# A change to a kernel

A Trainium2 kernel in raw Bass. Each change is traced through the code before it is run; then its result is given, and at the end why.

## The inputs

The reference program's inputs, by name, type and shape:

~~~text
L0_attn_x: float32 [4, 1024, 128]
L0_attn_qkv_w: float32 [128, 384]
L0_attn_qkv_b: float32 [384]
L0_attn_out_w: float32 [128, 128]
L0_attn_out_b: float32 [128]
L0_ffn_router_w: float32 [8, 128]
L0_ffn_rg: float32 [8, 128, 512]
L0_ffn_ru: float32 [8, 128, 512]
L0_ffn_rd: float32 [8, 512, 128]
L0_ffn_sg: float32 [128, 1024]
L0_ffn_su: float32 [128, 1024]
L0_ffn_sd: float32 [1024, 128]
L1_attn_ln_gamma: float32 [128]
L1_attn_ln_beta: float32 [128]
L1_attn_Wq: float32 [128, 128]
L1_attn_bq: float32 [128]
L1_attn_Wk: float32 [128, 128]
L1_attn_bk: float32 [128]
L1_attn_Wv: float32 [128, 128]
L1_attn_bv: float32 [128]
L1_attn_Wo: float32 [128, 128]
L1_attn_bo: float32 [128]
L1_attn_mu: float32 [1, 1, 1, 1]
L1_ffn_wqkv: float32 [2, 128, 1536]
L1_ffn_q_scale: float32 [2, 64]
L1_ffn_k_scale: float32 [2, 64]
L1_ffn_wo: float32 [2, 512, 128]
L1_ffn_ln_g: float32 [2, 128]
L1_ffn_ln_b: float32 [2, 128]
L1_ffn_w1: float32 [2, 128, 682]
L1_ffn_b1: float32 [2, 682]
L1_ffn_w2: float32 [2, 341, 128]
L1_ffn_b2: float32 [2, 128]
L2_attn_g: float32 [1]
L2_attn_uv_w: float32 [640, 128]
L2_attn_gamma: float32 [2, 128]
L2_attn_beta: float32 [2, 128]
L2_attn_w_rel: float32 [255]
L2_attn_o_w: float32 [128, 256]
L2_attn_res_scale: float32 [128]
L2_ffn_router_w: float32 [8, 128]
L2_ffn_wg: float32 [8, 128, 512]
L2_ffn_wu: float32 [8, 128, 512]
L2_ffn_wd: float32 [8, 512, 128]
L3_attn_Wq: float32 [128, 128]
L3_attn_Wk: float32 [128, 128]
L3_attn_Wv: float32 [128, 128]
L3_attn_Wb: float32 [16, 128]
L3_attn_Wo: float32 [128, 128]
L3_attn_conv_q: float32 [128, 4]
L3_attn_conv_k: float32 [128, 4]
L3_attn_conv_v: float32 [128, 4]
L3_attn_o_norm_w: float32 [8]
L3_ffn_W1: float32 [128, 512]
L3_ffn_b1: float32 [512]
L3_ffn_quantum_phases: float32 [512]
L3_ffn_quantum_weights_real: float32 [512]
L3_ffn_quantum_weights_imag: float32 [512]
L3_ffn_W2: float32 [512, 128]
L3_ffn_b2: float32 [128]
~~~

## The kernel

This version passes the check below. Parts that the changes do not touch are left out, as marked.

~~~python
from contextlib import ExitStack
import numpy as np
import concourse.bass as bass
from concourse import mybir
F32 = mybir.dt.float32
BF16 = mybir.dt.bfloat16
I32 = mybir.dt.int32
ALU = mybir.AluOpType
ACT = mybir.ActivationFunctionType
AX = mybir.AxisListType.X
NT = 4096
NC = 32
NB = 4
T = 1024
CAP = 640
SLOTS = 8 * CAP
S8 = 8.0 ** -0.5
LAST = "last"
class Signal:
    def __init__(self, sem):
        self.sem, self.n, self.at = sem, 0, {}
    def up(self, key=None, by=1):
        self.n += by
        self.at[key] = self.n
        return self.sem, by
class Rehearsal:
    def then_inc(self, sem, by):
        return self
# ... lines 29 to 35 stand in the diff
        self.op, self.met, self.real = op, met, real
    def wait_ge(self, signal, key=LAST):
        if key is LAST:
            count = signal.n
        else:
            count = signal.at[key] if self.real else signal.at.get(key, 0)
        if self.met.get(signal, 0) < count:
            self.met[signal] = count
            if self.real:
                self.op.wait_ge(signal.sem, count)
class Banks:
    def __init__(self):
        self.of, self.until = {}, {}
    def take(self, e, bank, key, *until):
        for signal, event in self.until.get(bank, ()):
            e.wait_ge(signal, event)
# ... lines 52 to 69 left out
    def sb(self, shape, dt=F32, c=None):
        self.n += 1
        return (c or self.ctx).enter_context(self.nc.sbuf_tensor(f"t{self.n}", shape, dt))
# ... lines 73 to 108 left out
def program(nc, a, out):
    ctx = ExitStack()
    with ctx:
        core = Core(nc, ctx)
        sb, dram, stage, sig = core.sb, core.dram, core.stage, core.sig
        PS = ctx.enter_context(nc.psum_tensor("PS", [128, 8, 512], F32))
        PM, PV, SC = sig("pe_products"), sig("pe_weighted"), sig("pe_scores")
        AC, PW = sig("act_done"), sig("act_weights")
        DV, DG = sig("dve_done"), sig("dve_gated")
        PO = sig("pool_done")
# ... lines 119 to 138 left out
        def norm_dve(e, src, dst, eps, tag, counted=False):
            if not counted:
                for c in range(NC):
                    e.op.bn_stats(stats[:, c, :], src[:, c, :]).then_inc(*DV.up())
                e.wait_ge(DV)
            for c in range(NC):
                e.op.bn_aggr(mv[:, c, :], stats[:, c, :]).then_inc(*DV.up())
# ... lines 146 to 148 left out
            e.op.reciprocal(rs[:], rs[:]).then_inc(*DV.up())
# ... lines 150 to 153 left out
            for c in range(0, NC, 2):
                e.op.tensor_scalar(dst[:, c, :], src[:, c, :], rs[:, c:c + 1], nm[:, c:c + 1], ALU.mult,
                                   ALU.add).then_inc(*DV.up((tag, c)))
        def norm_act(e, src, dst, tag):
# ... lines 158 to 160 left out
            for c in range(1, NC, 2):
                e.op.activation(dst[:, c, :], src[:, c, :], ACT.Identity, bias=nm[:, c:c + 1],
                                scale=rs[:, c:c + 1]).then_inc(*AC.up((tag, c)))
        def turn_pe(e, src, tag, ring, wait, evac, n=NC):
            for j in range(n // 4):
                wait(j)
                b = take(e, ring.next(), (tag, "turn", j), *[(s, (tag, "turned", j)) for s in evac(j)])
                for k in range(4):
                    t = e.op.transpose(PS[:, b, k * 128:(k + 1) * 128], src[:, 4 * j + k, :], ident[:])
# ... lines 170 to 180 left out
        def turn_dve_scaled(e, dst, tag, scale, bias, n=NC):
            for j in range(n // 4):
                e.wait_ge(PM, (tag, "turn", j))
                e.op.tensor_scalar(dst[:, 512 * j:512 * j + 512], PS[:, bank((tag, "turn", j)), :], scale, bias,
# ... lines 185 to 189 left out
        def norm_stage(src, dst, eps, tag, turned=None, load=None, scale=None, bias=None, counted=False,
# ... lines 191 to 193 left out
            def pe(e):
# ... lines 195 to 199 left out
                turn_pe(e, dst, tag, Ring(*range(8)), wait, only_dve if scale is not None else alternate)
            def act(e):
                norm_act(e, src, dst, tag)
                if turned is not None and scale is None:
                    turn_act(e, turned, tag)
            def dve(e):
                if load:
                    e.wait_ge(LD, "x")
                norm_dve(e, src, dst, eps, tag, counted)
                if turned is None:
                    return
                if scale is None:
                    turn_dve(e, turned, tag)
                else:
                    turn_dve_scaled(e, turned, tag, scale, bias)
            stage(pe=pe if turned is not None else None, act=act, dve=dve, sp=sp if load else also_sp,
                  pool=pool)
        def attention(first, wq, wk, wv, bq, bk, bvb, wo, extra, load, row, mix=None, also=None):
            with ExitStack() as c:
                KP = 48
# ... lines 220 to 222 left out
                NU = 2 * NB
                TILES = ((0, 3), (3, 3), (6, 2))
                Qx = [sb([128, 4, T], BF16, c) for _ in range(2)]
                Kx = [sb([128, 4, T], BF16, c) for _ in range(2)]
                Vx = [sb([128, 8, 16, 9], F32, c) for _ in range(2)]
                part = [[sb([128, 512], BF16, c) for _ in range(3)] for _ in range(2)]
                QF = sb([128, 512], F32, c)
                R1 = sb([128, 512], F32, c)
                P = [sb([128, 4 if first else 8, 512], F32, c) for _ in range(4)]
                OS = sb([128, 512], F32, c)
                ATT = sb([128, 8, 128], F32, c)
                ATT_T = [sb([128, 512], F32, c) for _ in range(2)]
                rc = sb([128, 2, 2, 4], F32, c)
                if first:
                    MX = [sb([128, 2, 8], F32, c) for _ in range(2)]
                    M = sb([128, 2, 8], F32, c)
                    MP = sb([128, 2, 2, 8], F32, c)
# ... lines 240 to 245 stand in the diff
                    RB = sb([128, NR, 2, 128], F32, c)
                qD = dram([2, NB, 3, 128, T], BF16)
                ONES = sig("ones_in")
                SENT = [sig("parts_out0"), sig("parts_out1")]
                HEADS = [sig("heads_in0"), sig("heads_in1")]
                MOUT = sig("max_out")
                MIN = [sig("max_in0"), sig("max_in1")]
                HEAD0 = [sig("first_pair_in0"), sig("first_pair_in1")]
                first_parts = (part, [[P[3][:, y, 256 * x:256 * x + 256].bitcast(BF16) for y in range(3)]
                                      for x in range(2)])
                consts = [P[3][0:3, y, 0:256].bitcast(BF16) for y in ((3,) if first else (4, 5, 6, 7))]
                QS = ((QF, P[0][:, 0, :]), (P[0][:, 2, :], P[1][:, 0, :]))
                RS = ((R1, P[0][:, 1, :]), (P[0][:, 3, :], P[1][:, 1, :]))
                W = (wq, wk)
                BB = (bq, bk)
                NX = len(wq)
                PVB, MISC = 6, 7
                def order():
# ... lines 264 to 266 left out
                        if i:
                            yield "split", 0, (i - 1) // 2, (i - 1) % 2
                    yield "split", 0, 1, 1
                    for kq in range(2):
                        yield "v", 0, kq
                    yield "fetch", 0
                    if row is not None:
                        yield "bias",
                    if first:
                        for p in range(2):
                            for qc in range(8):
                                yield "max", p, qc
                            yield "parts", p
                            yield "send", p
                    for p in range(NP):
                        for k in range(8):
# ... lines 283 to 288 stand in the diff
                                if k or p:
                                    yield ("pv", p, k - 1) if k else ("pv", p - 1, 7)
                                if k == 0 and 2 <= p + 1 < NP:
                                    yield "parts", p + 1
                                if k == 1 and 2 <= p + 1 < NP:
                                    yield "send", p + 1
                            else:
                                for ti in range(3):
                                    yield "tile", p, k // 4, k % 4, ti
                                    if ti == 0 and (k > 5 or k < 2 and p):
                                        yield "pv", p if k > 1 else p - 1, 2 * ((k + 2) % 8) + 1
                                    if ti == 2 and (k > 4 or k == 0 and p):
                                        yield "pv", p if k else p - 1, 2 * ((k + 3) % 8)
                                if k == 1 and p:
                                    yield "evac", p - 1
                            if k == 3 and p:
# ... lines 305 to 317 left out
                def spread(p, k):
                    b, i = p // 8, p % 8
                    if i == 0 and b and k >= 4:
                        yield ("turn", "proj")[k % 2], b - 1, (k - 4) // 2
                    if b + 1 < NB and i in (1, 2, 3) and k in (2, 5, 7):
                        f = 3 * (i - 1) + (2, 5, 7).index(k)
                        if f < 4 * NX:
                            q = f // NX
                            yield "qk", b + 1, q // 2, q % 2, f % NX
                            if f % NX == NX - 1:
                                yield "split", b + 1, q // 2, q % 2
                    if b + 1 < NB and i == 5 and k in (5, 7):
                        yield "v", b + 1, (k - 5) // 2
                def taken(p, k):
                    if k < 0:
                        p, k = p - 1, 7
                    return p and k == 3 or any(True for _ in spread(p, k))
# ... lines 335 to 340 stand in the diff
                    if p:
                        e.wait_ge(HEADS[p // 4 % 2], p // 4)
                    else:
                        for side in range(2):
                            e.wait_ge(HEAD0[side], 0)
                RANKS = ((0, 0, 0, 1, 1, 2), (0, 1, 2, 0, 1, 0))
                def first_rows(e, side, qi, hf):
                    e.wait_ge(PO, ("split", 0, qi, hf))
                    for j, p3 in enumerate(RANKS[qi]):
                        lo, ns = 64 * side + 8 * j, slice(512 * hf, 512 * hf + 512)
                        e.op.dma_start((Qx, Kx)[qi][0][lo:lo + 8, 0, ns],
                                       first_parts[qi][hf][p3][64 * side:64 * side + 8, :]).then_inc(*HEAD0[side].up(0, 16))
                def const_rows(e):
                    e.wait_ge(DV, "ones")
                    for u in range(2):
                        for lo in (KP, 64 + KP):
                            for x, (dst, src, n) in enumerate(
                                    ((Kx, consts[0], 2),) if first else
                                    ((Kx, consts[0], 1), (Kx, consts[1], 1), (Kx, consts[2], 1), (Qx, consts[3], 3))):
                                at = lo + x % 3
                                e.op.dma_start(dst[u][at:at + n, :, :].rearrange("p h (a n) -> p (h a) n", a=2),
                                               src[0:n, :].unsqueeze(1).broadcast_to([n, 8, 512])).then_inc(
                                    *ONES.up("ones", 16))
                def mate(p):
                    return p + 2 if p + 2 < NP else None
                def loaded(e):
                    if load:
                        e.wait_ge(LD, "w")
                    else:
                        e.wait_ge(LD)
                def pe(e):
                    n = 0
                    ring = Ring(4, 5, MISC) if first else Ring(MISC)
                    early = Ring(0, 1, 2, 3)
                    ends = Ring(4, 5) if first else Ring(0, 3)
                    loaded(e)
                    def maxima(p, qc, side, hf):
                        j, lo = p % 4, 64 * side
# ... lines 379 to 387 stand in the diff
                        j, lo = p % 4, 64 * side
                        return e.op.matmul(PS[:, bk, :], Kx[p // 4 % 2][lo:lo + rows, j, kb * 128:kb * 128 + 128],
                                           Qx[p // 4 % 2][lo:lo + rows, j, hf * 512:hf * 512 + 512], start=True,
                                           stop=True)
                    for what, *i in order():
                        if what == "qk":
                            b, qi, hf, x = i
                            bm = early.next() if b == 0 else ring.next()
                            take(e, bm, (what, *i), (DV, (what, *i)))
                            e.op.matmul(PS[:, bm, :], W[qi][x], XT[:, b * T + hf * 512:b * T + hf * 512 + 512],
                                        start=True, stop=True).then_inc(*PM.up((what, *i)))
                        elif what == "v":
                            b, kq = i
                            bm = take(e, ring.next(), (what, *i), (DV, (what, *i)))
                            for k in range(4):
                                x0 = b * T + (4 * kq + k) * 128
# ... lines 404 to 406 left out
                        elif what == "max":
                            p, qc = i
                            for hf in range(2):
                                for side in range(2):
                                    maxima(p, qc, side, hf)
# ... lines 412 to 417 left out
                        elif what == "step":
# ... lines 419 to 422 left out
                            for side in range(2):
                                for hf in range(2):
                                    bs = take(e, ring.next(), (what, p, k, side, hf), (PW, (p, k, side, hf)))
                                    score(bs, p, k, side, hf).then_inc(*SC.up((p, k, side, hf)))
                                    if mate(p) is not None:
                                        maxima(mate(p), k, 1 - side, hf)
# ... lines 429 to 447 left out
                        elif what == "pv":
# ... lines 449 to 457 left out
                            for side in range(2):
                                for hf in range(2):
                                    gq = 32 * (2 * side + hf)
                                    x = 2 * hf + side
                                    src = P[(8 * p + kb) % 4][:, x, :] if first else P[kb // 2][:, 4 * (kb % 2) + x, :]
                                    t = e.op.matmul(PS[gq:gq + 9, PVB, :], Vx[p // 8 % 2][:, kb, 8 * side + p % 8, :],
                                                    src, start=kb == 0, stop=kb == 7)
# ... lines 465 to 488 left out
                def act(e):
# ... lines 490 to 495 left out
                    for what, *i in order():
# ... lines 497 to 500 left out
                        elif what == "split" and i[0] == 0:
                            b, qi, hf = i
                            e.wait_ge(DV, ("less", qi, hf))
                            e.op.copy(first_parts[qi][hf][1][:], QS[qi][hf][:]).then_inc(*AC.up(("middle", qi, hf)))
                            if qi or hf:
                                first_rows(e, 1, (2 * qi + hf - 1) // 2, 1 - hf)
                            if qi and hf:
                                first_rows(e, 1, 1, 1)
                        elif what == "step":
                            p, k = i
                            x = 8 * p + k
                            if x > 3:
                                e.wait_ge(PV, ((x - 4) // 8, (x - 4) % 8))
                            elif x == 3:
                                third_free(e)
                            for side in range(2):
                                for hf in range(2):
# ... lines 518 to 523 stand in the diff
                            bk = 3 * (n % 2)
                            n += 1
                            e.wait_ge(SC, (what, *i))
                            if ps:
                                x = 12 * p + 3 * blk + ti
                                dst = SGM[x % 3][:, 0:nu, :]
                                if x > 2:
                                    e.wait_ge(DG, ((x - 3) // 12, (x - 3) // 3 % 4, (x - 3) % 3))
                            else:
                                dst = P[blk][:, u0:u0 + nu, :]
                                if p:
                                    e.wait_ge(PV, (p - 1, 2 * blk + 1))
                                elif blk == 3 and ti == 0:
                                    third_free(e)
                            if gated(p, ps):
                                t = e.op.activation(dst, PS[:, bk:bk + nu, :], ACT.Sigmoid, scale=S8)
                            else:
                                t = e.op.activation(dst, PS[:, bk:bk + nu, :], ACT.Exp, scale=S8)
# ... lines 542 to 548 left out
                def dve(e):
                    def then():
                        e.wait_ge(DV)
                        return e.op
                    e.op.memset(PS[:, PVB, :], 0.0).then_inc(*DV.up("zeroed"))
                    e.op.memset(consts[-1][0:2 if first else 3, :], 1.0).then_inc(*DV.up("ones"))
                    def minus_mu():
                        nmu, mu, parts = extra
                        e.op.tensor_scalar(nmu, mu, -1.0 / S8, None, ALU.mult).then_inc(*DV.up())
                        for x in range(3):
                            then().tensor_copy(parts[:, x:x + 1], nmu).then_inc(*DV.up())
                            if x < 2:
                                then().tensor_tensor(nmu, nmu, parts[:, x:x + 1], ALU.subtract).then_inc(*DV.up())
                        e.wait_ge(DV)
                        for x in range(3):
                            e.op.tensor_copy(consts[x][0:1, :], parts[0:1, x:x + 1].broadcast_to([1, 512])).then_inc(
                                *DV.up("ones"))
                    loaded(e)
                    def maxima(p, qc, side):
# ... lines 568 to 573 stand in the diff
                    for what, *i in order():
                        if what == "qk":
                            b, qi, hf, x = i
                            bb = BB[qi][x]
                            e.wait_ge(PM, (what, *i))
                            if b == 0:
                                src = PS[:, bank((what, *i)), :]
                                if first:
                                    e.op.scalar_tensor_tensor(
                                        out=(QS, RS)[x][qi][hf][:], in0=src, scalar=bb,
                                        in1=extra[x][:, hf * 512:hf * 512 + 512], op0=ALU.add,
                                        op1=ALU.mult).then_inc(*DV.up((what, *i)))
                                    if x:
                                        then().tensor_tensor(QS[qi][hf][:], QS[qi][hf][:], RS[qi][hf][:], ALU.add).then_inc(
                                            *DV.up(("sum", qi, hf)))
                                else:
                                    e.op.tensor_scalar(QS[qi][hf][:], src, bb, None, ALU.add).then_inc(
# ... lines 591 to 603 left out
                        elif what == "split" and i[0] == 0:
                            b, qi, hf = i
                            e.wait_ge(AC, ("high", qi, hf))
                            e.op.tensor_tensor(QS[qi][hf][:], QS[qi][hf][:], first_parts[qi][hf][0][:],
                                               ALU.subtract).then_inc(*DV.up(("less", qi, hf)))
# ... lines 609 to 624 left out
                        elif what == "max":
                            p, qc = i
                            for side in range(2):
                                maxima(p, qc, side)
                        elif what == "step":
                            p, k = i
                            if mate(p) is not None:
                                for side in range(2):
                                    maxima(mate(p), k, 1 - side)
                        elif what == "parts":
                            p, = i
                            then().tensor_scalar(M[:], MX[p % 2][:], -1.0, None, ALU.mult).then_inc(
# ... lines 637 to 662 left out
                        elif what == "divide":
# ... lines 664 to 666 left out
                            then().reciprocal(rc[:], view[:, :, :, :, 8]).then_inc(*DV.up())
# ... lines 668 to 683 left out
                        elif what == "proj":
# ... lines 685 to 687 left out
                            if row is not None:
# ... lines 689 to 695 left out
                def pool(e):
                    def then():
                        e.wait_ge(PO)
                        return e.op
                    for x in Vx:
                        e.op.memset(x[:], 0.0).then_inc(*PO.up())
                    e.wait_ge(PO)
                    for x in Vx:
                        e.op.memset(x[:, :, :, 8:9], 1.0).then_inc(*PO.up("vz"))
                    if mix:
                        e.wait_ge(GYS[0])
                        e.wait_ge(GYS[1])
                    for what, *i in order():
                        if what == "bias":
                            loaded(e)
                            if also:
                                e.wait_ge(DV, "also")
                            e.op.tensor_tensor(X[:], X[:], bc3(row[:]), ALU.add).then_inc(*PO.up("bias"))
                        elif what == "row":
                            ch, = i
                            if ch < NC:
# ... lines 717 to 722 stand in the diff
                            if b == 0:
                                e.wait_ge(AC, ("middle", qi, hf))
                                pt = first_parts[qi][hf]
                                e.op.tensor_tensor(pt[2][:], QS[qi][hf][:], pt[1][:], ALU.subtract).then_inc(
                                    *PO.up(("split", b, qi, hf)))
                                continue
                            e.wait_ge(DV, ("qk", b, qi, hf, NX - 1))
                            if first:
                                then().tensor_tensor(QF[:], QF[:], R1[:], ALU.add).then_inc(*PO.up())
                            if b == 1:
                                for side in range(2):
                                    e.wait_ge(HEAD0[side], 0)
                            if qi:
                                e.wait_ge(SENT[hf], (b, 0, hf))
                            else:
                                e.wait_ge(SENT[hf], (b - 1, 1, hf))
# ... lines 739 to 743 left out
                def sp(e):
# ... lines 745 to 751 left out
                    for what, *i in order():
# ... lines 753 to 766 left out
                        elif what == "fetch":
# ... lines 768 to 774 left out
                            for qi, rank in enumerate(RANKS):
                                dst = (Qx, Kx)[qi][u % 2]
                                for side in range(2):
                                    h0, h1 = 64 * side + 32 * (u % 2) + 8 * own, 64 * side + 32 * (u % 2) + 32
                                    for j, p3 in enumerate(rank):
                                        lo = 64 * side + 8 * j
                                        e.op.dma_start(dst[lo:lo + 8, own:4, :],
                                                       qD[qi, b, p3, h0:h1, :].rearrange("(h d) t -> d h t", d=8)
                                                       ).then_inc(*HEADS[u % 2].up(u, 16))
                            if u == 0 and first:
                                const_rows(e)
                        elif what == "send":
# ... lines 787 to 793 left out
                            for side in range(2):
                                lo = 64 * side + KP
                                e.op.dma_start(Qx[p // 4 % 2][lo:lo + 2, p % 4, :], mD[p, side]).then_inc(
# ... lines 797 to 804 left out
        NR = 8
        GR = [sig(f"row_in{i}") for i in range(NR)]
        SENT = sig("rows_sent")
        def row_stats(e, ch):
            e.wait_ge(DV)
            e.op.bn_stats(stats[:, ch, :], X[:, ch, :]).then_inc(*DV.up())
        class Mixture:
# ... lines 812 to 821 left out
            def consts(self, e):
                for t, src in ((self.rw, a[self.router]), (self.pri, a["prio"]), (self.tri, a["tri"]),
                               (self.ones, a["ones"]), (self.tok, a["tok"])):
                    e.op.dma_start(t[:], src).then_inc(*RT.up("route", 16))
# ... lines 826 to 833 left out
            def bits_pool(self, e):
                for r, bit in enumerate(range(28, -1, -2)):
                    for k in range(3):
                        e.op.memset(self.bits[:, r, k:k + 1], (k + 1) << bit).then_inc(*PO.up("bits"))
            def weights(self, e, x):
                w, i = self.ws[x % self.slots], x % self.slots
                for t, name in zip(w, self.names):
                    src = a[self.pre + name][x]
                    if t is w[2]:
                        src = src.rearrange("(k p) h -> p k h", p=128)
                    e.op.dma_start(t[:], src).then_inc(*self.WE[i].up(x, 16))
# ... lines 845 to 858 left out
            def route_pe(self, e):
# ... lines 860 to 870 left out
                def flip(key, *tiles):
                    e.wait_ge(DV, key)
                    for i, x in enumerate(tiles):
# ... lines 874 to 897 left out
            def route_act(self, e):
# ... lines 899 to 901 left out
                e.wait_ge(DV, "less")
                e.op.activation(self.E1[:], self.LG[:], ACT.Exp).then_inc(*AC.up("exp"))
            def route_dve(self, e):
# ... lines 905 to 909 left out
                def then():
                    e.wait_ge(DV)
                    return e.op
# ... lines 913 to 928 left out
                if not self.second:
                    e.wait_ge(AC, "mean_root")
                    then().reciprocal(m[:], m[:]).then_inc(*DV.up())
                    then().tensor_tensor(LG[:], LG[:], bc(m), ALU.mult).then_inc(*DV.up())
                then().tensor_reduce(p1[:], LG[:], AX, ALU.max).then_inc(*DV.up())
                then().tensor_tensor(LG[:], LG[:], bc(p1), ALU.subtract).then_inc(*DV.up("less"))
# ... lines 935 to 937 left out
                then().reciprocal(m[:], m[:]).then_inc(*DV.up())
# ... lines 939 to 957 left out
                then().reciprocal(m[:], m[:]).then_inc(*DV.up())
# ... lines 959 to 981 left out
                else:
# ... lines 983 to 986 left out
                    for r, bit in enumerate(range(28, -1, -2)):
# ... lines 988 to 991 left out
                        for k in range(3):
                            e.op.tensor_scalar(GE[k], WT, zf[:, k:k + 1], None, ALU.is_ge, ALU.add,
                                               accum_out=cnt[:, 0, k:k + 1]).then_inc(*DV.up(("count", bit)))
# ... lines 995 to 1028 left out
                for k, K in enumerate((K1, K2)):
                    yield
                    dst, src, w = self.picks[k]
# ... lines 1032 to 1039 left out
                    then().tensor_copy(src[:], m[:]).then_inc(*DV.up())
                    then().tensor_tensor(m[:], m[:], p1[:], ALU.add).then_inc(*DV.up())
                    then().tensor_copy(dst[:], m[:]).then_inc(*DV.up("picks"))
            def send(self, e):
                e.wait_ge(GZ, "zeros")
                for ch in range(NC):
                    for dst, src, w in self.picks:
# ... lines 1047 to 1049 left out
            def gather(self, e, RB, ch, S=DV):
                if ch >= NR:
                    e.wait_ge(S, ("row", ch - NR))
                for k, (dst, src, w) in enumerate(self.picks):
                    e.op.indirect_dma_start(
                        RB[:, ch % NR, k, :], None, GY,
                        bass.IndirectOffsetOnAxis(ap=src[:, ch:ch + 1], axis=0)).then_inc(*GR[ch % NR].up(ch, 16))
            def combine_pool(self, e, RB, ch):
                y = RB[:, ch % NR]
                e.wait_ge(GR[ch % NR], ch)
                for k, (dst, src, w) in enumerate(self.picks):
# ... lines 1061 to 1064 left out
            def combine(self, e, RB, ch):
                e.wait_ge(GR[ch % NR], ch)
                for k, (dst, src, w) in enumerate(self.picks):
                    e.wait_ge(DV)
                    e.op.scalar_tensor_tensor(out=X[:, ch, :], in0=RB[:, ch % NR, k, :], scalar=w[:, ch:ch + 1],
# ... lines 1070 to 1176 left out
        def shared_expert(mix, sg, su, sd, load):
            nf = 8
            with ExitStack() as c:
# ... lines 1180 to 1193 left out
                def pe(e):
# ... lines 1195 to 1198 left out
                    for what, j, f in order():
# ... lines 1200 to 1210 left out
                        elif what == "down":
                            b = take(e, ring2.next(), ("d", j), (DV, ("x", j)))
                            for k in range(4):
                                for f in range(nf):
                                    e.wait_ge(DV, (j, f))
                                    t = e.op.matmul(PS[:, b, k * 128:(k + 1) * 128],
                                                    H[j % 2][:, f, k * 128:(k + 1) * 128], sd[:, f, :], start=f == 0,
# ... lines 1218 to 1249 left out
        def norm_twice(gb, load):
            with ExitStack() as c:
# ... lines 1252 to 1258 left out
                def act(e):
# ... lines 1260 to 1264 left out
                    for ch in range(1, NC, 2):
                        e.op.activation(XA[:, ch, :], X[:, ch, :], ACT.Identity, bias=n2[:, ch:ch + 1],
                                        scale=r2[:, ch:ch + 1]).then_inc(*AC.up(("xa", ch)))
                def dve(e):
                    def then():
                        e.wait_ge(DV)
                        return e.op
                    for ch in range(NC):
                        e.op.bn_aggr(mv[:, ch, :], stats[:, ch, :]).then_inc(*DV.up())
                    then().tensor_scalar(rs[:], mv[:, :, 1], 1e-5, None, ALU.add).then_inc(*DV.up("var"))
                    e.wait_ge(AC, "root")
                    e.op.reciprocal(rs[:], rs[:]).then_inc(*DV.up())
# ... lines 1277 to 1282 left out
                    then().reciprocal(r2[:], r2[:]).then_inc(*DV.up())
# ... lines 1284 to 1292 left out
        class LocalLoads:
# ... lines 1294 to 1298 left out
            def load(self, e):
                e.op.dma_start(self.wqkv[:], a["L1_ffn_wqkv"][0]).then_inc(*self.W1.up("w", 16))
                e.op.dma_start(self.xp[:], a["xpos"]).then_inc(*self.XB.up("w", 16))
                for l in range(2):
                    for i, nme in enumerate(("q", "k")):
# ... lines 1304 to 1306 left out
        def local_layers(ahead):
# ... lines 1308 to 1312 left out
            with ExitStack() as c0:
# ... lines 1314 to 1348 left out
                def load_ffn(e, l):
# ... lines 1350 to 1352 left out
                    for k, n in enumerate(sizes):
# ... lines 1354 to 1361 left out
                def local_attention(l):
# ... lines 1363 to 1365 left out
                    with ExitStack() as c:
# ... lines 1367 to 1513 left out
                        def act(e):
# ... lines 1515 to 1521 left out
                            for what, n in rounds(("proj", 1), ("v", 1), ("root", 2), ("pT", 5), ("scores", 4), ("qkT", 3),
# ... lines 1523 to 1548 left out
                                elif what == "scores":
# ... lines 1550 to 1552 left out
                                    for h in (0, 2, 4, 6, 1, 3, 5, 7):
                                        e.op.activation(PB[i][:, h, :], PS[:, SB + h % 2, 128 * (h // 2):128 * (h // 2) + 128],
                                                        ACT.Exp, bias=mx[i][:, h:h + 1],
                                                        accum_out=su[i][:, h:h + 1]).then_inc(*AC.up(("exp", n, h)))
# ... lines 1557 to 1568 left out
                        def dve(e):
                            def then():
                                e.wait_ge(DV)
                                return e.op
# ... lines 1573 to 1586 left out
                            for what, n in rounds(("cos", 1), ("scores", 4), ("lengths", 3), ("pT", 5), ("y", 6), ("add", 1),
# ... lines 1588 to 1608 left out
                                elif what == "lengths":
                                    if n % 2 == 0:
# ... lines 1611 to 1613 left out
                                        then().reciprocal(r[:], r[:]).then_inc(*DV.up(("lengths", n // 2)))
# ... lines 1615 to 1621 left out
                                elif what == "scores":
# ... lines 1623 to 1625 left out
                                    e.op.tensor_reduce(
                                        mx[i][:].rearrange("p (a b) -> p b a", b=2),
                                        PS[:, SB:SB + 2, :].rearrange("p b (a n) -> p b a n", a=4), AX, ALU.max,
                                        negate=True).then_inc(*DV.up(("max", n)))
                                elif what == "share":
                                    e.wait_ge(AC, ("exp", n, 7))
                                    e.op.reciprocal(su[i][:], su[i][:]).then_inc(*DV.up(("share", n)))
# ... lines 1633 to 1638 left out
                                elif what == "stats":
                                    if n > 31 - 5 and n < 30:
                                        b = n - 27
                                        e.wait_ge(SHIFT[b], "rows")
                                        for ch in range(8 * b, 8 * b + 8):
                                            e.op.bn_stats(stats[:, ch, :], HK[:, ch, :]).then_inc(*DV.up())
                                        e.wait_ge(DV)
                                        for ch in range(8 * b, 8 * b + 8):
                                            e.op.bn_aggr(mv[:, ch, :], stats[:, ch, :]).then_inc(*DV.up())
# ... lines 1648 to 1682 left out
                def local_ffn(l):
                    with ExitStack() as c:
# ... lines 1685 to 1707 left out
                        def pe(e):
                            ring, ring2 = Ring(*range(6)), Ring(6, 7)
                            e.wait_ge(W3)
                            for what, j, k in order():
# ... lines 1712 to 1730 left out
                                elif what == "down":
                                    b = take(e, ring2.next(), ("d", j), (DV, ("y", j)))
                                    for q in range(4):
                                        for k, n in enumerate(sizes):
# ... lines 1735 to 1739 left out
                        def act(e):
# ... lines 1741 to 1744 left out
                            for what, j, k in order():
                                if what == "norm":
                                    for ch in (4 * j + 1, 4 * j + 3):
                                        e.op.activation(HK[:, ch, :], HK[:, ch, :], ACT.Identity, bias=nm[:, ch:ch + 1],
                                                        scale=rs[:, ch:ch + 1]).then_inc(*AC.up(("norm", j)))
                                elif what == "turn":
                                    if j % 2:
                                        e.wait_ge(PM, ("turn", j))
                                        e.op.activation(HT[:, 512 * j:512 * j + 512], PS[:, bank(("turn", j)), :],
                                                        ACT.Identity, bias=gl[:, 1:2], scale=gl[:, 0:1]).then_inc(
# ... lines 1755 to 1762 left out
                        def dve(e):
                            e.wait_ge(SHIFT[3])
                            for ch in range(24, NC):
                                e.op.bn_stats(stats[:, ch, :], HK[:, ch, :]).then_inc(*DV.up())
                            e.wait_ge(DV)
                            for ch in range(24, NC):
                                e.op.bn_aggr(mv[:, ch, :], stats[:, ch, :]).then_inc(*DV.up())
# ... lines 1770 to 1772 left out
                            e.op.reciprocal(rs[:], rs[:]).then_inc(*DV.up())
# ... lines 1774 to 1825 left out
        def layer_two():
            sc = 128.0 ** -0.5
            with ExitStack() as c:
# ... lines 1829 to 1841 left out
                with ExitStack() as c1:
                    XS = sb([128, NC, 128], c=c1)
                    sv, cc = sb([128, NC], c=c1), sb([128, NC], c=c1)
                    def sp(e):
# ... lines 1846 to 1848 left out
                        for t, src in ((w, a["L2w"]), (gam, a["L2g"]), (rope, a["rope2"].rearrange("k p t -> p k t")),
# ... lines 1850 to 1852 left out
                            e.op.dma_start(t[:], src).then_inc(*GC.up("w", 16))
# ... lines 1854 to 1862 left out
                    def act(e):
# ... lines 1864 to 1867 left out
                        for ch in range(1, NC, 2):
                            e.op.activation(XN[:, ch, :], X[:, ch, :], ACT.Identity, bias=nm[:, ch:ch + 1],
                                            scale=rs[:, ch:ch + 1]).then_inc(*AC.up(("xn", ch)))
                        turn_act(e, XT, "xn")
                        e.wait_ge(DV, "cc")
                        for ch in range(1, NC, 2):
                            e.wait_ge(AC, ("xn", ch))
                            e.op.activation(XS[:, ch, :], XN[:, ch, :], ACT.Copy, scale=cc[:, ch:ch + 1]).then_inc(
                                *AC.up(("xs", ch)))
                        turn_act(e, XST, "xs")
                    def dve(e):
                        def then():
                            e.wait_ge(DV)
                            return e.op
                        for ch in range(NC):
                            e.op.bn_aggr(mv[:, ch, :], stats[:, ch, :]).then_inc(*DV.up())
                        then().tensor_scalar(rs[:], mv[:, :, 1], 1e-5, None, ALU.add).then_inc(*DV.up("var"))
                        e.wait_ge(AC, "root")
                        e.op.reciprocal(rs[:], rs[:]).then_inc(*DV.up())
# ... lines 1887 to 1895 left out
                        then().reciprocal(cc[:], cc[:]).then_inc(*DV.up())
# ... lines 1897 to 1905 left out
                def unit(bs):
                    route = bs[0] == 0
                    last = bs[-1]
                    with ExitStack() as c1:
# ... lines 1910 to 1918 left out
                        else:
                            RB = sb([128, NR, 2, 128], c=c1)
# ... lines 1921 to 1983 left out
                        def pe(e):
# ... lines 1985 to 1989 left out
                            for what, b, jb in order():
# ... lines 1991 to 1993 left out
                                elif what in ("base", "u"):
                                    for x, q in enumerate((0, 128) if what == "u" else (512, 640)):
# ... lines 1996 to 2035 left out
                        def act(e):
                            for what, b, jb in order():
# ... lines 2038 to 2058 left out
                                elif what == "score":
# ... lines 2060 to 2063 left out
                                    for hf in range(2):
                                        o = kr[:, 512 * hf:512 * hf + 512]
                                        if jb < 2 and hf:
                                            e.wait_ge(DV, ("edge", b, jb))
                                            t = e.op.activation(o, tmp[jb][:], ACT.Relu, scale=sc)
                                        else:
                                            e.wait_ge(PM, ("s", b, jb, hf))
                                            t = e.op.activation(o, PS[:, bank(("s", b, jb, hf)), :], ACT.Relu,
                                                                scale=sc, bias=w254[:, 0:1])
# ... lines 2073 to 2076 left out
                            def then():
                                e.wait_ge(DV)
                                return e.op
# ... lines 2080 to 2139 left out
        def delta_net(ffn):
# ... lines 2141 to 2145 left out
            with ExitStack() as c:
# ... lines 2147 to 2158 left out
                with ExitStack() as c1:
# ... lines 2160 to 2190 left out
                    def sp(e):
                        for n, (k, b) in enumerate(work):
# ... lines 2193 to 2218 left out
                    def pe(e):
# ... lines 2220 to 2224 left out
                        def squares(n, src):
                            k, b = work[n]
                            e.wait_ge(AC, ("square", n))
                            for hf in range(2):
                                t = e.op.matmul(PS[32 * b:32 * b + 32, 4 + hf, :], BO[:, 0, :],
                                                src[:, 512 * hf:512 * hf + 512], start=True, stop=True)
# ... lines 2231 to 2241 left out
                        for n, (k, b) in enumerate(work):
# ... lines 2243 to 2269 left out
                    def act(e):
                        e.wait_ge(CW)
                        for k in range(3):
                            for j in (1, 3):
                                e.op.activation(DG[:, k, j, :], ident[:], ACT.Copy, scale=cv[:, k, j:j + 1]).then_inc(
                                    *AC.up("diagonals"))
                        ffn.theta_act(e)
                        for n, (k, b) in enumerate(work):
# ... lines 2278 to 2316 left out
                    def dve(e):
                        def then():
                            e.wait_ge(DV)
                            return e.op
# ... lines 2321 to 2357 left out
                        then().reciprocal(NH, NH).then_inc(*DV.up("root"))
# ... lines 2359 to 2406 left out
                MAGIC, TURN, FW = ffn.MAGIC, ffn.TURN, ffn.FW
# ... lines 2408 to 2412 left out
                NEAR = 1 - 2e-6
# ... lines 2414 to 2427 left out
                for b, g in enumerate((22, 23, 25, 26)):
# ... lines 2429 to 2535 left out
                def act(e):
# ... lines 2537 to 2556 left out
                    def turns(i):
                        e.wait_ge(PM, ("h", i))
                        e.op.activation(RT[:], PS[:, REST, :], ACT.Identity, bias=wb[:, i % 4:i % 4 + 1],
                                        scale=0.1 * TURN).then_inc(*AC.up(("turned", i)))
                        e.op.activation(DA, ident[:], ACT.Copy, scale=A[:, i % 4:i % 4 + 1]).then_inc(*AC.up())
# ... lines 2562 to 2565 left out
                    def sine(i):
                        e.wait_ge(PM, ("r", i))
                        e.op.activation(ST, PS[:, REST, :], ACT.Sin, bias=wbs[:, i % 4:i % 4 + 1],
                                        scale=0.1 * NEAR).then_inc(*AC.up(("sin", i)))
                    def relu(i):
# ... lines 2571 to 2574 left out
                        e.op.activation(hidden_rows(j, k), PS[:, HID, :].rearrange("p (q n) -> p q n", q=4), ACT.Relu,
# ... lines 2576 to 2580 left out
                    e.op.activation(DC[:], ident[:], ACT.Copy, scale=-1 / (0.1 * TURN)).then_inc(*AC.up("diagonals"))
# ... lines 2582 to 2623 left out
                def dve(e):
                    def then():
                        e.wait_ge(DV)
                        return e.op
# ... lines 2628 to 2639 left out
                    def root(x):
                        rs_ = RS[:, :, PIECES[x][0]:PIECES[x][1]]
                        e.wait_ge(AC, ("root", x))
                        then().reciprocal(rs_, rs_).then_inc(*DV.up(("recip", x)))
# ... lines 2644 to 2721 left out
                    def then():
                        e.wait_ge(PO)
                        return e.op
# ... lines 2725 to 2729 left out
        class LastFfn:
            MAGIC = 12582912.0
            PI = 3.1415925
            TURN = 1 / (2 * np.pi)
# ... lines 2734 to 2763 left out
            def theta_dve(self, e):
                MAGIC, PI, TURN = self.MAGIC, self.PI, self.TURN
# ... lines 2766 to 2770 left out
                def then():
                    e.wait_ge(DV)
                    return e.op
# ... lines 2774 to 2793 left out
        with ExitStack() as c:
# ... lines 2795 to 2800 left out
            with ExitStack() as c1:
                mix = Mixture(c, c1, "L0_ffn_", ("rg", "ru", "rd"), "L0r", False, 8)
                sg, su, sd = sb([128, 1024], c=c1), sb([128, 1024], c=c1), sb([128, 8, 128], c=c1)
                def load_x(e):
# ... lines 2805 to 2808 left out
                    for t, src in ((sg, a["L0_ffn_sg"]), (su, a["L0_ffn_su"]),
                                   (sd, a["L0_ffn_sd"].rearrange("(k p) h -> p k h", p=128))):
                        e.op.dma_start(t[:], src).then_inc(*SH.up("w", 16))
                    mix.zeros(e)
                norm_stage(X, XN, 1e-5, "n0", XT, load_x, pool=mix.zero_pool)
                def load_first(e):
                    for x in range(8):
                        mix.weights(e, x)
                    for t, src in ((w, a["L0w"]), (bqk, a["L0b"]), (cs_, a["rope0"].rearrange("k p t -> p k t")),
# ... lines 2818 to 2820 left out
                        e.op.dma_start(t[:], src).then_inc(*LD.up("w", 16))
                shared_expert(mix, sg, su, sd, load_first)
# ... lines 2823 to 2829 left out
        with ExitStack() as c0:
            ahead = LocalLoads(c0)
            with ExitStack() as c:
# ... lines 2833 to 2838 left out
                def load_second(e):
                    e.op.dma_start(gb[:], a["L1p"]).then_inc(*LD.up("w", 16))
                    for t, src in ((w, a["L1w"].rearrange("k p f -> p k f")),
                                   (bv, a["L1_attn_bv"].unsqueeze(0).broadcast_to([128, 128])),
                                   (row, a["L1_attn_bo"].unsqueeze(0).broadcast_to([128, 128]))):
                        e.op.dma_start(t[:], src).then_inc(*LD.up("w", 16))
# ... lines 2845 to 2941 left out
~~~

## The check

Each version is built for the chip and then run in the instruction-level simulator with its race detector on. The run must end, and the outputs must be finite and agree with the reference within bounds. A version can fail by a data race, a semaphore race, a deadlock, NaN or inf, wrong values, a read of memory that it has not written, or a refusal by the build. The simulator fills memory that was never written with NaN and refuses most reads of bytes that still belong to an earlier tile.

## Change 1, to the kernel above

~~~diff
--- before.py
+++ after.py
@@ -29,7 +29,7 @@
     def nothing(self, *args, **kw):
         return self
     matmul = transpose = activation = copy = mul = memset = tensor_copy = tensor_scalar = nothing
-    tensor_tensor = scalar_tensor_tensor = tensor_reduce = bn_stats = bn_aggr = reciprocal = nothing
+    tensor_tensor = scalar_tensor_tensor = tensor_reduce = tensor_tensor_reduce = bn_stats = bn_aggr = reciprocal = nothing
     dma_start = indirect_dma_start = nothing
 class Lane:
     def __init__(self, op, met, real):
@@ -240,6 +240,8 @@
                     ML = sb([128, 2, 8], BF16, c)
                     mrow = sb([32, 128], BF16, c)
                     mD = dram([NP, 2, 2, T], BF16)
+                    NQ = [sb([128, 4, 2, 128], BF16, c) for _ in range(2)]
+                    RD = [sb([128, 512], F32, c) for _ in range(2)]
                 else:
                     SGM = [sb([128, 3, 512], F32, c) for _ in range(3)]
                 if mix:
@@ -283,6 +285,8 @@
                             if p % 4 == 0 and k == 0 and p // 4 + 1 < NU:
                                 yield "fetch", p // 4 + 1
                             if first:
+                                if p % 4 == 1 and k == 0 and p // 4 + 1 < NU:
+                                    yield "negate", p // 4 + 1
                                 if k == 1 and p:
                                     yield "evac", p - 1
                                 yield "step", p, k
@@ -335,6 +339,12 @@
                 def fills(p, k, ti):
                     return 2 <= k <= 4 and (ti == 2 or not taken(p, k - 1)) or (
                         k == 5 and ti < 2 and not taken(p, 4))
+                HALVED = (0, 3)
+                def halved(p, qc):
+                    return p > 3 and qc in HALVED
+                def halved_before(p, qc):
+                    x = HALVED.index(qc)
+                    return (p, HALVED[x - 1]) if x else (p - 1, HALVED[-1])
                 def gated(p, ps):
                     return ps != p % 2
                 def rows_in(e, p):
@@ -379,9 +389,16 @@
                         if hf == 0:
                             take(e, 2 * side, ("max", p, qc, side), (DV, ("max", p, qc, side)))
                             rows_in(e, p)
+                        less = hf == 1 and halved(p, qc)
                         t = e.op.matmul(PS[:, 2 * side + hf, :],
                                         Qx[p // 4 % 2][lo:lo + KP, j, qc * 128:qc * 128 + 128],
-                                        Kx[p // 4 % 2][lo:lo + KP, j, hf * 512:hf * 512 + 512], start=True, stop=True)
+                                        Kx[p // 4 % 2][lo:lo + KP, j, hf * 512:hf * 512 + 512], start=True,
+                                        stop=not less)
+                        if less:
+                            e.wait_ge(PO, ("negate", p // 4))
+                            t = e.op.matmul(PS[:, 2 * side + 1, :],
+                                            NQ[p // 4 % 2][lo:lo + KP, j, HALVED.index(qc), :],
+                                            Kx[p // 4 % 2][lo:lo + KP, j, 0:512], start=False, stop=True)
                         if hf:
                             t.then_inc(*PM.up(("max", p, qc, side)))
                     def score(bk, p, kb, side, hf, rows=KS):
@@ -518,6 +535,13 @@
                                     e.wait_ge(SC, (p, k, side, hf))
                                     e.op.activation(P[x % 4][:, 2 * hf + side, :], PS[:, bank((what, p, k, side, hf)), :], ACT.Exp,
                                                     scale=S8).then_inc(*PW.up((p, k, side, hf)))
+                                if mate(p) is not None and halved(mate(p), k):
+                                    m, sd = mate(p), 1 - side
+                                    e.wait_ge(PM, ("max", m, k, sd))
+                                    if (m, k) != (4, HALVED[0]):
+                                        e.wait_ge(DV, ("max", *halved_before(m, k), sd))
+                                    e.op.activation(RD[sd][:], PS[:, 2 * sd + 1, :], ACT.Relu).then_inc(
+                                        *AC.up(("more", m, k, sd)))
                         elif what == "tile":
                             p, ps, blk, ti = i
                             u0, nu = TILES[ti]
@@ -568,6 +592,13 @@
                         e.wait_ge(PM, ("max", p, qc, side))
                         if p > 1:
                             e.wait_ge(DV, ("neg", p - 2))
+                        if halved(p, qc):
+                            e.wait_ge(AC, ("more", p, qc, side))
+                            e.op.tensor_tensor_reduce(
+                                out=RD[side][:], in0=PS[:, 2 * side, :], in1=RD[side][:], scale=1.0, scalar=-3e38,
+                                op0=ALU.add, op1=ALU.max,
+                                accum_out=MX[p % 2][:, side, qc:qc + 1]).then_inc(*DV.up(("max", p, qc, side)))
+                            return
                         e.op.tensor_reduce(MX[p % 2][:, side, qc:qc + 1],
                                            PS[:, 2 * side:2 * side + 2, :].rearrange("p a n -> p (a n)"), AX,
                                            ALU.max).then_inc(*DV.up(("max", p, qc, side)))
@@ -717,6 +748,15 @@
                                 mix.gather(e, RB, ch, PO)
                             if ch > 3:
                                 mix.combine_pool(e, RB, ch - 4)
+                        elif what == "negate":
+                            u, = i
+                            e.wait_ge(HEADS[u % 2], u)
+                            for lo in (0, 64):
+                                src = Qx[u % 2][lo:lo + KP, :, :].rearrange("p h (q t) -> p h q t", q=8)
+                                for x, qc in enumerate(HALVED):
+                                    then().tensor_scalar(NQ[u % 2][lo:lo + KP, :, x, :], src[:, :, qc, :], -1.0, None,
+                                                         ALU.mult).then_inc(*PO.up(("negate", u)))
+                            e.wait_ge(PO)
                         elif what == "split":
                             b, qi, hf = i
                             pt = part[hf]
~~~

### Trace

1. The hunks, in order.
   - `Rehearsal` gains `tensor_tensor_reduce`.
   - Two buffers are added for `first`: `NQ`, 2 x [128,4,2,128] BF16, and `RD`, 2 x [128,512] F32.
   - `order()` yields `"negate", p // 4 + 1` at p % 4 == 1, k == 0.
   - `HALVED`, `halved` and `halved_before` are defined.
   - PE `maxima` may add a second matmul into bank 2*side+1, after a wait on PO.
   - ACT adds Relu from bank 2*sd+1 into `RD[sd]`, counting AC "more".
   - DVE `maxima` may use `tensor_tensor_reduce` on bank 2*side and `RD[side]`, writing a column of `MX`.
   - Pool adds "negate": Qx to NQ, counting PO.

2. Arithmetic. Bank 2s holds S0 = q·K[0:512]. Bank 2s+1 gets q·K[512:1024] with `stop=not less`, then (-q)·K[0:512] with `start=False`, so it holds S1 - S0. Relu gives max(S1-S0, 0). DVE adds S0, giving max(S0,S1) element by element, and reduces with max from -3e38. That is the row maximum over 1024 keys, as `tensor_reduce` gave. Negation of bf16 is exact, and rows lo:lo+48 are the same in both operands. Is the group's has_written state safe? The PSUM page of the Trainium skill says `first_mm` clears the bits of the bank's written quadrants and then sets them. The second matmul writes the same 128 partitions and 512 columns, and PE issues nothing else into that bank between, so it adds. Rounding of S1-S0 is at fp32 level.

3. Shapes. NQ slice `[lo:lo+KP, j, x, :]` is [48,128]; the moving operand is [48,512]; the output is one bank. Pool's output is [48,4,128] and its source `[:, :, qc, :]` of "p h (q t)", q=8, is [48,4,128]. The starts are partitions 0 and 64, and Pool has no PSUM operand. ACT reads one fp32 bank and writes 512 fp32 to SBUF. DVE takes one PSUM tensor and one SBUF tensor, within the limit of one PSUM input. `out` equals `in1` at identical addresses.

4. Does every "negate" come before its use? u = p//4+1: at p=1 u=1, at p=5 u=2, at p=25 u=7; at p=29 u=8 is not below NU=8. PE first needs u at mate(p)=4u, which is step p=4u-2: p=2 for u=1, 6 for u=2, 26 for u=7. Each follows its negate in the order. PE's key `("negate", p // 4)` ranges over 1 to 7, since `halved` needs p > 3. The key counts to the last of four ops, each after `then()`, so all four are covered.

5. Does Pool read loaded rows? `e.wait_ge(HEADS[u % 2], u)` covers the six DMAs per side for Qx (and Kx), 8 rows each, 48 rows. Rows 48 and 49, written by "send", lie outside lo:lo+48. For u >= 1 the whole of heads 0:4 should come with this count; the definition of `own` is left out, though only u=0 has the separate `HEAD0` transfers printed.

6. Is Qx overwritten while Pool reads it? Fetch u+2 comes at p=4(u+1) and reuses slot u%2. Its waits are left out. Its destination Kx is read by scores up to p=4u+3, so the already needed protection follows PE past those steps. PE passed `e.wait_ge(PO, ("negate", u))` at p=4u-2, earlier in its queue. Pool's reads therefore precede any such fetch, and so does Pool's wait on HEADS u before the next increments of that semaphore.

7. Can Pool overwrite NQ[u%2] early? For u=3 it waits HEADS[1] at 3, whose fetch replaces unit 1. PE's last NQ[1] read for unit 1 is the mate p=7 at step p=5, k=3; scores of p=7 come later. Matmuls complete in program order, so that chain covers the NQ reads. The final `e.wait_ge(PO)` only settles Pool's own ops.

8. ACT placement. The `if mate(p)` is inside `for side`, after the hf loop, so sd is 1 and then 0. PE issues score(side,0), max(1-side,0), score(side,1), max(1-side,1) with PM. ACT waits SC for both halves and then PM `("max", m, k, sd)`: all issued by PE in that side. Does PE need a later ACT item to get there? Its ring is 4,5,7: score(1,0) needs at most the exp three allocations back, which stands before this side's Relu. Score(1,1) needs PW of (0,1) or an earlier one, also before that Relu. The mate's `take` waits DV max of the previous qc. No cycle inside a step.

9. RD reuse. First trip (m=4,k=0): no wait and no earlier reader. At (4,3) it waits DV max(4,0,sd); at (5,0) DV max(4,3,sd); at (31,3) DV max(31,0,sd). These are exactly the previous reads and in-place writes of RD[sd]. DVE reads after `e.wait_ge(AC, ("more", p, qc, side))`, and DVE's 1-side matches sd. Both keys exist for k = 0 and 3 with m >= 4.

10. Cycle between ACT and DVE? ACT at (p,3) waits for DVE's step (p,0); at (p+1,0) it waits for DVE's (p,3). DVE at (p,0) waits for ACT's Relu at (p,0) and `("neg", p-2)` in mate numbering, which "parts" yielded one p earlier. These waits point to earlier order items or to the same step in the direction PE, ACT, DVE. Pool's negate waits for the fetch yielded one p earlier; for even u the batch's splits come at i in 1..3, before fetch at i=4 and negate at i=5. No cycle appears.

11. PSUM conflicts. During Relu on bank 2sd+1, DVE can read only the other pair for the opposite side, or bank 2sd after AC "more". DVE's earlier two-bank read of this pair is ended, because PE's `take(e, 2 * side, ...)` waited for it before rewriting. PE's next write into either bank of the pair waits DV max, which itself followed AC "more". Bank 2sd+1 is thus released after both readers, although only bank 2*side is named in `take`. Waits sit on producing instructions.

12. Accumulator column: MX[p%2] is protected by `("neg", p - 2)` before either branch, and "parts" reads through `then()`, a full DV wait that includes the new increment.

13. Space: NQ adds 2 x 2048 B and RD 2 x 2048 B, 8192 B per partition. The `first` case prints 32 KiB for P against 64 KiB plus 18 KiB of SGM in the other case. The whole total rests on left-out allocations and cannot be formed.

14. Other engines meet the new "negate" item; the printed chains test names, and items such as "fetch" already pass through them. The `tensor_tensor_reduce` keyword form (scale, scalar, op0, op1, accum_out) is consistent with out = in0 op0 in1 and a max reduction; the Trainium skill does not say more about it. Relu is in every table set.

15. Weighing. The riskiest new access is ACT's write of `RD[sd]` against DVE's in-place use, closed by `e.wait_ge(DV, ("max", *halved_before(m, k), sd))`. The bank read by ACT is closed by DVE's wait on "more" ahead of the count that PE takes. No fault is found in order, values or shapes. What remains is the unseen space total and the build's acceptance of the new instruction. The forecast is a pass.

Verdict before the run: it passes the check (chance of passing: 80 in 100).

### Result

The version failed with a data race.

~~~text
RaceCondition: Serialization hazard (Pool instruction with Q7 core 4 reading SBUF partitions 64-79 then Pool instruction with Q7 core 0 reading SBUF partitions 64-79): the earlier instruction completes at semaphore $129 >= 64 and engine Pool has only waited for $129 >= 32 when the current instruction issues; two Q7 cores both reading, or both writing, the same 16 SBUF partitions at the same time can corrupt data and hang the Pool engine (seen on trn2 hardware). Make the Pool engine wait for the earlier instruction's completion before it issues the current one.
Earlier instruction:
I-12225 :  PL DMACopy out=[dt.float32@t116_set+1152:[[2048, 128], [1, 128]]] in=[dt.float32@scr11_set:[[128, 5121], [1, 128]], dt.int32@t22_set+12:[[32, 128], [1, 1]], R[Pool_last_index_12223]] queue=qPoolDynamic mode=Copy oob_is_err=True cce_op=AluOpType.bypass single_packet=False ant_dge_precooked=False  update:S[row_in4]+=16
Current instruction:
I-12278 :  PL TensorScalarPtr wait:S[pool_done]>=84 out=[dt.bfloat16@t112_set+65536:[[1024, 48], [256, 4], [1, 128]]] in=[dt.bfloat16@t82_set+262144:[[4096, 48], [1024, 4], [1, 128]], -1] op0=AluOpType.mult reverse0=False op1=AluOpType.bypass reverse1=False apply_transpose=False is_tensor_scalar_addr=False is_scalar_tensor_tensor=False is_tensor_tensor_scan=False negate_second_output=False  update:S[pool_done]++1
~~~

## Trying a fix

The message names two Pool instructions. The earlier is a `gather` DMA of chunk 12, reading its index column (`t22_set+12`) on 128 partitions, where Q7 core 4 serves 64-79. The current one is the new "negate" `tensor_scalar` at `lo` = 64; cores count from the operand's start, so core 0 reads 64-79. Each chunk adds 2 x 16 to its `GR` signal: chunk 4 brings `row_in4` to 32, chunk 12 to 64. `combine_pool` trails `gather` by four chunks, so Pool had waited only for 32. `then()` covers `PO`, not `GR`. The loop `for lo in (0, 64)` set it off. Pool must wait for every issued gather first. Some of the eight rings may be open, so all are needed; one partition-0 operand would touch rows that "send" writes.

~~~diff
--- before.py
+++ after.py
@@ -752,4 +752,6 @@
                             u, = i
                             e.wait_ge(HEADS[u % 2], u)
+                            for ready in GR:
+                                e.wait_ge(ready)
                             for lo in (0, 64):
                                 src = Qx[u % 2][lo:lo + KP, :, :].rearrange("p h (q t) -> p h q t", q=8)
~~~

Pool itself issues the gathers, so the default key counts exactly those already issued, as `e.wait_ge(PO)` does for compute. They need nothing later from Pool, so no cycle arises; later gathers are ordered after the waits. Both NQ halves stay separated by `then()`, and the closing PO wait protects the next gather. No space is added. The remaining risk is a hidden fault in the new reduction or in the left-out bookkeeping of signals, so a pass is likely but not certain. Chance of passing: 77 in 100.

The patched version passed the check.

The run confirms the cause, though the patched version was not run on a chip. The added waits order every issued gather before the 64-start operands, so the patch cures the fault. They also hold back the `lo` = 0 operands, whose cores agree with the gathers', and give up that overlap. `combine_pool` trails by four, so at most four of the eight signals are open at one "negate"; the loop over all eight covers whichever four these are, and "so all are needed" holds only in that sense.

## Why change 1 failed

The rule comes from the message: two Q7 cores must not both read, or both write, the same 16 SBUF partitions at once, and cores are counted from an operand's start partition. The printed Pool operands of the passing kernel start at partition 0, so the cores agreed even with gathers in flight. The hazard is real on trn2: by the message it can corrupt data and hang the Pool engine.

The trace in hindsight. Step 3 noted "The starts are partitions 0 and 64" and asked only whether the operands were legal. It never asked which Q7 core serves partition 64.

Step 7 came closest with "The final `e.wait_ge(PO)` only settles Pool's own ops". It never listed the Pool-issued DMAs that PO leaves open. Of the new item, step 14 asked only how the other engines pass over it, and not what Pool itself still had in flight.

Both halves of the gap are printed: `gather` counts on `GR[ch % NR]`, and `negate` waits only for HEADS and PO. Setting the lo = 64 operand beside a gather index that starts at partition 0 would have exposed the differing cores.

Step 15's "No fault is found in order" is therefore false. So is its "What remains is the unseen space total and the build's acceptance of the new instruction", and the access it calls the riskiest was not the one that failed. The trace's work on RD, the banks and the accumulation was beside this fault, and the patched version keeps those lines and passes.

To carry over. When a Pool compute instruction is added, list the earlier Pool instructions that may still be in flight, the indirect DMAs among them. Where different start partitions make two different cores both read, or both write, the same 16 partitions, check that Pool has waited for the earlier instruction's completion, by a wait on its semaphore or an explicit drain. A wait on Pool's compute semaphore does not cover the DMAs.
